# Two graph attention layers followed by a feed-forward network

A Trainium2 kernel in raw Bass, and a series of changes to it. Each change is traced through the code, then its result is given.

Each attention layer runs 16 units, several per loop trip, and a unit covers the 16 source tiles of 128 rows. For each tile the scalar engine (or the vector engine for `vector_tiles`) compares a row of scores with a threshold, the vector engine ANDs the result with `near8` into a ring of eight mask slots, and the tensor engine multiplies the masks with the packed values into eight PSUM banks. The packed values are an fp32 product split into three bf16 parts, made in turn by `build` on the vector engine and by `high` and `middle` on the scalar engine. Before the first layer's masks exist, `adj_in`, four slots of 8192 bytes per partition, occupies the same bytes from the arena's start as that layer's mask ring, eight slots of 2 × 2048 bytes. Semaphore counts order everything, with opening increments such as `MASKS0` and `MASK_SLOTS` standing for uses that precede the first unit.

## The inputs

The reference program's inputs, by name, type and shape:

~~~text
x: float32 [2048, 512]
adj: float32 [2048, 2048]
L0_gnn_W_seq: float32 [512, 512]
L0_gnn_a1: float32 [32]
L0_gnn_a2: float32 [32]
L0_gnn_W_out: float32 [512, 512]
L0_gnn_b_out: float32 [512]
L1_gnn_W: float32 [8, 512, 64]
L1_gnn_a1: float32 [8, 64]
L1_gnn_a2: float32 [8, 64]
L1_gnn_W1: float32 [256, 512]
L1_gnn_b1: float32 [256]
L1_gnn_W2: float32 [128, 256]
L1_gnn_b2: float32 [128]
L1_gnn_W3: float32 [256, 128]
L1_gnn_b3: float32 [256]
L1_gnn_W4: float32 [512, 256]
L1_gnn_b4: float32 [512]
~~~

## The kernel

This version passes the check below. Parts that the changes do not touch are left out, as marked.

~~~python
from contextlib import ExitStack
import concourse.bass as bass
from concourse import mybir
ds = bass.ds
P = 128
N = 2048
D = 512
T = N // P
KT = D // P
PARTS = 3
UNITS = 16
MASK_SLOTS = 8
STEP_SLOTS = 6
AHEAD = 3
NORM_AT = (6, 8, 10, 12)
THR_AT, HIGH_AT, MIDDLE_AT, BUILD_AT = 9, 10, 13, (4, 11, 15)
BANKS = 8
FIRST_SHARES = 2
EARLY = 3
ADJ_SLOTS = 4
MASKS0 = 2 * T
BIG = 2.0 ** 80
TIE = 60.0
MINUS8 = 0xB8B8B8B8
LIFT = 64.0
EPS = 1e-5
def slot_rounds(count, slots):
    rounds = -(-count // slots)
    slot = [i for r in range(rounds) for i in range(count // rounds + (r < count % rounds))]
    last = [max(j for j in range(i - count, i) if slot[j % count] == slot[i]) for i in range(count)]
    return slot, last
class Layer:
    def __init__(self, name, heads, body_units, vector_tiles, whole_tiles):
        self.name = name
        self.H = heads
        self.DH = D // heads
        self.C = self.DH + 1
        self.W = heads * N // UNITS
        self.NI = self.W // P
        self.per_bank = self.NI // BANKS
        self.UH = UNITS // heads
        self.PT = T // self.UH
        self.TILE = 2 * PARTS * self.C
        self.SB = body_units
        self.Q = UNITS // body_units
        self.vector_tiles = vector_tiles
        self.whole_tiles = whole_tiles
        self.scalar_tiles = [t for t in range(T) if t not in vector_tiles]
        self.step_slot, self.step_last = slot_rounds(len(self.scalar_tiles) * body_units, STEP_SLOTS)
    def head(self, q, s):
        return self.SB // self.UH * q + s // self.UH
    def pack_slot(self, s):
        return s // self.UH % 2
    def share(self, s):
        return slice(self.half(s) * self.PT, (self.half(s) + 1) * self.PT)
    def half(self, s):
        return s % self.UH
L0 = Layer("l0", 16, 2, (4, 9, 14), (0, 2, 4, 5, 6, 8, 10, 12, 14))
L1 = Layer("l1", 8, 4, (), ())
LAYERS = (L0, L1)
def gat_kernel(nc, xT, x, adjT, w_seq, a1_0, a2_0, w_out, b_out, w_heads, a1_1, a2_1,
               w1T, b1, w2T, b2, w3T, b3, w4T, b4, out, rows, x1_keep):
    dt = mybir.dt
    ALU = mybir.AluOpType
    ACT = mybir.ActivationFunctionType
    X = mybir.AxisListType.X
    f32, bf16, f8, u32 = dt.float32, dt.bfloat16, dt.float8e4, dt.uint32
    RMAX = bass.bass_isa.ReduceOp.max
    ctx = ExitStack()
    with ctx:
        def sb(name, shape, dtype):
            return ctx.enter_context(nc.sbuf_tensor(name, shape, dtype))
        def sem(name):
            return ctx.enter_context(nc.semaphore(name))
# ... lines 75 to 98 left out
        BB = sb("BB", [P, T * 16 * 2], f32)
# ... lines 100 to 110 left out
        rstd = sb("rstd", [P, T], f32)
        RING0, ROW0 = 0, MASK_SLOTS * 2 * L0.W
        PACK0 = ROW0 + 2 * 4 * L0.W
        RING1, ROW1 = 0, MASK_SLOTS * 2 * L1.W
        PACK1 = ROW1 + 2 * 4 * L1.W
        ARENA = PACK0 + 2 * 2 * T * L0.TILE
        ROW_AT = {"l0": ROW0, "l1": ROW1}
        PACK_AT = {"l0": PACK0, "l1": PACK1}
# ... lines 119 to 125 left out
        TMP = T * D
# ... lines 127 to 133 left out
        psum = ctx.enter_context(nc.psum_tensor("psum", [P, BANKS, 512], f32))
# ... lines 135 to 146 left out
        S = {}
# ... lines 148 to 185 left out
        def bb(lay):
            return BB[:, 0:T * lay.H * 2].rearrange("p (t h m) -> p t h m", t=T, m=2)
        def wv(lay):
            return ww[:, 0:T * lay.H * 2].rearrange("p (h t m) -> p h t m", t=T, m=2)
        def thrv(lay):
            return thr[:, 0:T * lay.H * 2].rearrange("p (h m t) -> p h m t", t=T, m=2)
        def abv(lay):
            return ab[:, 0:T * 2 * lay.H].rearrange("p (t c) -> p t c", t=T)
        def prodv(lay):
            return prod[:, 0:lay.PT * 2 * lay.C].rearrange("p (t m c) -> p t m c", t=lay.PT, m=2)
        def width(tiles):
            return tiles.stop - tiles.start
        def masks(lay, slot, m):
            o = (slot * 2 + m) * lay.W
            return flat.bitcast(f8)[:, o:o + lay.W]
        def row(lay, slot):
            o = ROW_AT[lay.name] // 4 + slot * lay.W
            return flat[:, o:o + lay.W]
        def pack(lay, slot):
            o = PACK_AT[lay.name] // 2 + slot * T * lay.TILE
            return flat.bitcast(bf16)[:, o:o + T * lay.TILE].rearrange(
                "p (t m r c) -> p t m r c", t=T, m=2, r=PARTS)
        def bank_out(lay, it, m0, m1):
            c = PARTS * lay.C
            o = (it % lay.per_bank) * 2 * c
            return psum[:, it // lay.per_bank, o + m0 * c:o + m1 * c]
        def near(lay, s, t):
            return near8[:, t, lay.half(s) * lay.W:(lay.half(s) + 1) * lay.W]
        def v_bank(lay, t):
            return 6 if lay is L1 and t < 8 else 4 + t % 3
        BLOCK = 3
        FREED = T - BLOCK
        block = ctx.enter_context(nc.Block())
        @block.sync
        def _(sp):
            def store_rows(lay):
                sp.wait_ge(S[lay.name, "scores_copied"], 4)
                sp.dma_start(rows[0:lay.H, :], scT[0:lay.H, :]).then_inc(S[lay.name, "a_rows_out"], 16)
            def load_row(lay, q, s):
                units = rows[0:lay.H, :].rearrange("h (g n) -> (h g) n", g=lay.UH)
                sp.dma_start(row(lay, s), units[ds(2 * q + s, 1), :].partition_broadcast(P))\
                    .then_inc(S[lay.name, f"row_loaded{s}"], 16)
            def first_rows(lay):
                sp.wait_ge(S[lay.name, "a_rows_out"], 16)
                for s in range(2):
                    load_row(lay, 0, s)
            def later_rows(lay):
                with sp.Fori(1, UNITS // 2, 1) as q:
                    for s in range(2):
                        sp.wait_ge(S[lay.name, "masks_made"], 2 * T * q + (T * s - T + MASKS0))
                        load_row(lay, q, s)
            sp.dma_start(w_proj[:, 0, :, :], w_seq.rearrange("(k p) n -> p k n", p=P)).then_inc(w_in[0], 16)
            for v, src in enumerate((a1_0, a2_0)):
                sp.dma_start(a_bc[:, v, 0:L0.DH], src.partition_broadcast(P)).then_inc(a_in[0], 16)
            for c in range(4):
                sp.dma_start(featT[:, 4 * c:4 * c + 4, :, :].rearrange("p t k n -> p (t k n)"),
                             xT[:, c, :]).then_inc(x_in[c], 16)
            for t in range(T):
                if t >= ADJ_SLOTS:
                    sp.wait_ge(adj_made, t - ADJ_SLOTS + 1)
                sp.dma_start(adj_in[:, t % ADJ_SLOTS, :], adjT[t * P:(t + 1) * P, :])\
                    .then_inc(adj_in_done[t % ADJ_SLOTS], 16)
# ... lines 248 to 252 left out
                if t == 7:
                    store_rows(L0)
                if t == 13:
                    sp.wait_ge(S["l1", "wa_made"], 1)
                    first_rows(L0)
            for dst, src in ((b_out_sb[:, :], b_out.partition_broadcast(P)),
                             (b1_sb[:, :], b1), (b2_sb[:, :], b2), (b3_sb[:, :], b3)):
                sp.dma_start(dst, src).then_inc(const_in, 16)
            sp.wait_ge(S["l0", "v_ready"], T)
            sp.dma_start(w_proj[:, 0, :, :], w_out.rearrange("(k p) n -> p k n", p=P)).then_inc(w_in[2], 16)
            later_rows(L0)
            sp.wait_ge(S["l0", "acc_ready"], BANKS * UNITS)
            for t in range(T):
                if t >= 2:
                    sp.wait_ge(resid_in[t % 2], 16 * (t // 2))
                sp.dma_start(resid[:, t, :], x[t * P:(t + 1) * P, :]).then_inc(resid_in[t % 2], 16)
            with sp.Fori(0, T // 2, 1) as q:
                for s in range(2):
                    sp.wait_ge(x1_made, 2 * q + (s + 1))
                    sp.dma_start(x1_keep[ds(2 * q + s, 1), :, :].rearrange("o p d -> p (o d)"),
                                 resid[:, ds(2 * q + s, 1), :].rearrange("p o d -> p (o d)"))\
                        .then_inc(x1_out, 16)
            store_rows(L1)
            sp.wait_ge(x1_out, 16 * T)
            sp.wait_ge(x1_turned, T)
            first_rows(L1)
            sp.wait_ge(S["l1", "v_ready"], T)
            for dst, src in ((w1_sb, w1T.rearrange("(k p) n -> p k n", p=P)),
# ... lines 281 to 284 left out
                sp.dma_start(dst, src).then_inc(net_in, 16)
            later_rows(L1)
            sp.wait_ge(S["l1", "acc_ready"], BANKS * UNITS)
            for t in range(T):
                if t >= 2:
# ... lines 290 to 310 left out
        def _(act):
            def exps(lay):
                n = lay.name
                act.wait_ge(S[n, "exps_ready"], 2)
                nc.scalar.activation(BB[:, 0:T * lay.H * 2], BB[:, 0:T * lay.H * 2], ACT.Exp)\
                    .then_inc(S[n, "exps_made"], 1)
                nc.scalar.activation(ww[:, 0:T * lay.H * 2], ww[:, 0:T * lay.H * 2], ACT.Exp)\
                    .then_inc(S[n, "exps_made"], 1)
            def copy_v(lay, t):
                act.wait_ge(S[lay.name, "v_ready"], t + 1)
                nc.scalar.activation(vals[:, t, :], psum[:, v_bank(lay, t), :], ACT.Copy)\
                    .then_inc(S[lay.name, "v_copied"], 1)
            def high(lay, slot, tiles, n_made):
                act.wait_ge(S[lay.name, "x_made"], n_made)
                nc.scalar.activation(pack(lay, slot)[:, tiles, :, 0, :], prodv(lay)[:, 0:width(tiles)],
                                     ACT.Copy).then_inc(S[lay.name, "hi_made"], 1)
            def middle(lay, slot, tiles, n_made):
                act.wait_ge(S[lay.name, "r_made"], n_made)
                nc.scalar.activation(pack(lay, slot)[:, tiles, :, 1, :], prodv(lay)[:, 0:width(tiles)],
                                     ACT.Copy).then_inc(S[lay.name, "mid_made"], 1)
            def compares(lay, v_left):
                n = lay.name
                mine = lay.scalar_tiles
                def compare(q, s, c):
                    t = mine[c]
                    use = c + s * len(mine)
                    last = lay.step_last[use]
                    last_tile = last // len(mine) * T + mine[last % len(mine)]
                    act.wait_ge(S[n, "masks_made"],
                                T * lay.SB * q + (last_tile + 1 + MASKS0))
                    act.sem_inc(act_gate, 1)
                    nc.scalar.activation(steps[:, lay.step_slot[use], 0:lay.W],
                                         row(lay, s % 2), ACT.Sigmoid,
                                         bias=thr_unit[:, s % 2, 0, t:t + 1], scale=BIG, saturate=False)\
                        .then_inc(S[n, "step_made"], 1)
                def unit_in(q, s):
                    act.wait_ge(S[n, f"row_loaded{s % 2}"], 16 * (lay.SB // 2) * q + 16 * (s // 2 + 1))
                    act.wait_ge(S[n, "thr_made"], lay.SB * q + (s + 1))
                def unit(q, s, build, done=0):
                    if not done:
                        unit_in(q, s)
                    nxt = s + lay.UH
                    args = (lay, lay.pack_slot(nxt), lay.share(s), lay.SB * q + (s + 1 + FIRST_SHARES))
                    for c, t in enumerate(mine):
                        if c >= done:
                            compare(q, s, c)
                        if build and t == HIGH_AT:
                            if lay.half(s) == 0 and not (isinstance(q, int) and q == 0 and s == 0):
                                act.wait_ge(S[n, "acc_ready"], BANKS * lay.SB * q + BANKS * s)
                            high(*args)
                        if build and t == MIDDLE_AT:
                            middle(*args)
                early = len([t for t in mine if t < EARLY])
                middle_of = v_left[len(v_left) - early - 1]
                for t in v_left:
                    if t == middle_of:
                        high(lay, 0, slice(0, T // 2), 1)
                        middle(lay, 0, slice(0, T // 2), 1)
                        unit_in(0, 0)
                    if t > middle_of:
                        compare(0, 0, t - middle_of - 1)
                    copy_v(lay, t)
                high(lay, 0, slice(T // 2, T), 2)
                middle(lay, 0, slice(T // 2, T), 2)
                for s in range(lay.SB):
                    unit(0, s, True, early if s == 0 else 0)
                with act.Fori(1, lay.Q - 1, 1) as q:
                    for s in range(lay.SB):
                        unit(q, s, True)
                for s in range(lay.SB):
                    unit(lay.Q - 1, s, s < lay.SB - lay.UH)
            for t in range(8):
                copy_v(L0, t)
            exps(L0)
            act.wait_ge(S["l0", "a_rows_out"], 16)
            compares(L0, range(8, T))
            for t in range(-1, T + 6):
                if 0 <= t + 1 < T:
                    act.wait_ge(h_turned, t + 2)
                    nc.scalar.activation(hT[:, (t + 1) % 2, :, :],
                                         psum[:, (t + 1) % 2, :].rearrange("p (k n) -> p k n", k=KT),
                                         ACT.Copy).then_inc(h_copied, 1)
                if t >= 4 and t % 4 == 0 and t <= T:
                    g = t // 4 - 1
                    act.wait_ge(var_made, g + 1)
# ... lines 396 to 404 left out
                if 0 <= t - 7 < 8:
                    copy_v(L1, t - 7)
            for t in range(8, 11):
                copy_v(L1, t)
            exps(L1)
            act.wait_ge(S["l1", "a_rows_out"], 16)
            act.wait_ge(x1_out, 16 * T)
            compares(L1, range(11, T))
            def enc_exp(t):
                act.wait_ge(min_made, t + 1)
                nc.scalar.activation(yb[:, t % 2, :], yb[:, t % 2, :], ACT.Exp).then_inc(exp_made, 1)
            def enc_copy(t):
                act.wait_ge(e_turned, t + 1)
                nc.scalar.activation(encT[:, t // 4 % 2, :, t % 4 * P:(t % 4 + 1) * P],
                                     psum[:, t % 2, :].rearrange("p (k n) -> p k n", k=KT),
                                     ACT.Copy).then_inc(e_copied, 1)
            def relu(c, i, dst, bank, bias):
                act.wait_ge(h_ready, 5 * c + i + 1)
                nc.scalar.activation(dst, psum[:, bank, :], ACT.Relu, bias=bias).then_inc(h_made, 1)
# ... lines 424 to 453 left out
        def _(dve):
            ordered = [0]
            def link(ins):
                ordered[0] += 1
                ins.then_inc(dve_order, 1)
                dve.wait_ge(dve_order, ordered[0])
            def scores_of_weights(lay, i, between=lambda: None):
                dve.wait_ge(w_in[i], 16)
                dve.wait_ge(a_in[i], 32)
                length = lay.DH if lay is L0 else D
                groups = KT * D // length
                for v in range(2):
                    link(nc.vector.tensor_tensor(
                        wprod.rearrange("p (g l) -> p g l", l=length),
                        w_proj[:, i, :, :].rearrange("p k n -> p (k n)").rearrange("p (g l) -> p g l", l=length),
                        a_bc[:, 2 * i + v, 0:length].unsqueeze(1).broadcast_to([P, groups, length]), ALU.mult))
                    last = nc.vector.tensor_reduce(
                        wa[:, i, :, v * lay.H:(v + 1) * lay.H],
                        wprod.rearrange("p (k h d) -> p k h d", k=KT, d=lay.DH), X, ALU.add)
                    if v == 0:
                        link(last)
                        between()
                    else:
                        last.then_inc(S[lay.name, "wa_made"], 1)
            def copy_scores(lay, c):
                n = lay.name
                dve.wait_ge(S[n, "scores_ready"], c + 1)
                nc.vector.tensor_copy(scT[0:2 * lay.H, c * 512:(c + 1) * 512], psum[0:2 * lay.H, 7, :])\
                    .then_inc(S[n, "scores_copied"], 1)
            def factors(lay):
                n, H = lay.name, lay.H
                dve.wait_ge(S[n, "ab_ready"], 1)
                link(nc.vector.tensor_copy(ab[:, 0:T * 2 * H], psum[:, 3, 0:T * 2 * H]))
                a_v, b_v = abv(lay)[:, :, 0:H], abv(lay)[:, :, H:2 * H]
                nc.vector.tensor_reduce(bmax_part[:, 0:H], b_v.rearrange("p t h -> p h t"), X, ALU.max)\
                    .then_inc(S[n, "bmax_part_made"], 1)
                thr_t = thrv(lay).rearrange("p h m t -> p m t h")
                nc.vector.tensor_scalar(thr_t[:, 0], b_v, BIG, TIE, ALU.mult, ALU.add)
                link(nc.vector.tensor_scalar(thr_t[:, 1], b_v, -1.0, None, ALU.mult))
                dve.wait_ge(S[n, "bmax_made"], 1)
                tv = tmp[:, 0:T * H].rearrange("p (t h) -> p t h", t=T)
                tw = tmp2[:, 0:T * H].rearrange("p (t h) -> p t h", t=T)
                bm = bmax[:, 0:H].unsqueeze(1).broadcast_to([P, T, H])
                nc.vector.tensor_tensor(tv, b_v, bm, ALU.subtract)
                link(nc.vector.tensor_tensor(tw, a_v, bm, ALU.add))
                nc.vector.tensor_scalar(bb(lay)[:, :, :, 0], tv, 1.0, LIFT, ALU.mult, ALU.add)
                nc.vector.tensor_scalar(bb(lay)[:, :, :, 1], tv, 0.2, LIFT, ALU.mult, ALU.add)\
                    .then_inc(S[n, "exps_ready"], 1)
                w_t = wv(lay).rearrange("p h t m -> p m t h")
                nc.vector.tensor_scalar(w_t[:, 0], tw, 0.8, 0.0, ALU.mult, ALU.min)
                nc.vector.tensor_scalar(w_t[:, 1], tw, -0.8, 0.0, ALU.mult, ALU.min)\
                    .then_inc(S[n, "exps_ready"], 1)
            def convert_adj(t):
                s = t % ADJ_SLOTS
                dve.wait_ge(adj_in_done[s], 16 * (t // ADJ_SLOTS + 1))
                nc.vector.tensor_scalar(near8[:, t, :], adj_in[:, s, :], 0.0, -1.0, ALU.is_gt, ALU.mult,
                                        saturate=False).then_inc(adj_made, 1)
            def enc_min(t):
                if t >= 2:
                    dve.wait_ge(enc_made, t - 1)
                nc.vector.tensor_scalar(yb[:, t % 2, :], feat[:, t, :], 0.0, None, ALU.min)\
                    .then_inc(min_made, 1)
            def enc_end(t):
                dve.wait_ge(exp_made, t + 1)
                nc.vector.scalar_tensor_tensor(out=feat[:, t, :], in0=yb[:, t % 2, :], scalar=-1.0,
                                               in1=feat[:, t, :], op0=ALU.add, op1=ALU.max)\
                    .then_inc(enc_made, 1)
            def enc(c):
                for t in range(4 * c, 4 * c + 4):
                    enc_min(t)
                    if t > 4 * c:
                        enc_end(t - 1)
                enc_end(4 * c + 3)
            def attention(lay):
                n = lay.name
                mine, theirs = lay.vector_tiles, lay.scalar_tiles
                SB, UH = lay.SB, lay.UH
                def thresholds(q, s):
                    nc.vector.tensor_copy(
                        thr_unit[:, s % 2, :, :],
                        thrv(lay)[:, ds(lay.head(q, s), 1), :, :].rearrange("p o m t -> p (o m) t"))\
                        .then_inc(S[n, "thr_made"], 1)
                def build(head, slot, tiles, made, step):
                    dst = pack(lay, slot)[:, tiles]
                    src = prodv(lay)[:, 0:width(tiles)]
                    if step == 0:
                        if not (isinstance(made, int) and made == 1):
                            dve.wait_ge(S[n, "lo_made"], made - 1)
                        b_h = bb(lay)[:, tiles, ds(head, 1), :].rearrange("p t o m -> p t (o m)")
                        v_h = vals[:, tiles, ds(head * lay.DH, lay.DH)]
                        nc.vector.tensor_tensor(
                            src[:, :, :, 0:lay.DH],
                            v_h.unsqueeze(2).broadcast_to([P, width(tiles), 2, lay.DH]),
                            b_h.unsqueeze(3).broadcast_to([P, width(tiles), 2, lay.DH]), ALU.mult)
                        nc.vector.tensor_copy(src[:, :, :, lay.DH], b_h)\
                            .then_inc(S[n, "x_made"], 1)
                    elif step == 1:
                        dve.wait_ge(S[n, "hi_made"], made)
                        nc.vector.tensor_tensor(src, src, dst[:, :, :, 0, :], ALU.subtract)\
                            .then_inc(S[n, "r_made"], 1)
                    else:
                        dve.wait_ge(S[n, "mid_made"], made)
                        nc.vector.tensor_tensor(dst[:, :, :, 2, :], src, dst[:, :, :, 1, :],
                                                ALU.subtract).then_inc(S[n, "lo_made"], 1)
                def mask(q, s, t):
                    slot = t % MASK_SLOTS
                    first = isinstance(q, int) and q == 0 and s == 0
                    if t in mine:
                        last_tile = T * s + (mine[mine.index(t) - 1] - (T if t == mine[0] else 0))
                        dve.wait_ge(S[n, "masks_made"], T * SB * q + (last_tile + 1 + MASKS0))
                        dve.sem_inc(dve_gate, 1)
                    if t < MASK_SLOTS and t + MASK_SLOTS >= FREED:
                        if not first:
                            dve.wait_ge(S[n, "acc_ready"], BANKS * SB * q + BANKS * s)
                    else:
                        done = max(BLOCK, t - MASK_SLOTS + 1) if t >= MASK_SLOTS \
                            else t + MASK_SLOTS + 1 - FREED
                        dve.wait_ge(S[n, "mask_slots_free"],
                                    SB * FREED * q + (FREED * s + done + MASK_SLOTS))
                    if t in mine:
                        c = mine.index(t)
                        dve.sem_inc(dve_gate, 1)
                        nc.vector.tensor_scalar(step_v[:, 0:lay.W], row(lay, s % 2),
                                                thr_unit[:, s % 2, 1, t:t + 1],
                                                None, ALU.is_ge, saturate=False)\
                            .then_inc(S[n, "compare_made"], 1)
                        dve.wait_ge(S[n, "compare_made"], SB * len(mine) * q + (len(mine) * s + c + 1))
                        src = step_v[:, 0:lay.W]
                    else:
                        c = theirs.index(t)
                        dve.wait_ge(S[n, "step_made"], SB * len(theirs) * q + (len(theirs) * s + c + 1))
                        src = steps[:, lay.step_slot[c + s * len(theirs)], 0:lay.W]
                    last = nc.vector.tensor_tensor(masks(lay, slot, 0).bitcast(u32), src.bitcast(u32),
                                                   near(lay, s, t).bitcast(u32), ALU.bitwise_and)
                    if t not in lay.whole_tiles:
                        last = nc.vector.scalar_tensor_tensor(
                            out=masks(lay, slot, 1).bitcast(u32), in0=src.bitcast(u32), scalar=MINUS8,
                            in1=near(lay, s, t).bitcast(u32), op0=ALU.bitwise_xor, op1=ALU.bitwise_and)
                    last.then_inc(S[n, "masks_made"], 1)
                c = PARTS * lay.C
                per = lay.per_bank * 2
                def drain_bank(q, s, b):
                    dve.wait_ge(S[n, "acc_ready"], SB * BANKS * q + (BANKS * s + b + 1))
                    nc.vector.tensor_reduce(
                        num[:, b * per * lay.C:(b + 1) * per * lay.C].rearrange("p (g c) -> p g c", c=lay.C),
                        psum[:, b, 0:per * c].rearrange("p (g r c) -> p g c r", g=per, r=PARTS),
                        X, ALU.add).then_inc(S[n, "acc_free"], 1)
                def normalise(q, s, step):
                    size = lay.NI * lay.C
                    nv = num[:, 0:2 * size].rearrange("p (t m c) -> p t m c", t=lay.NI, m=2)
                    dn = den[:, 0:size].rearrange("p (t c) -> p t c", t=lay.NI)
                    rc = rec[:, 0:lay.NI]
                    tiles = slice(lay.half(s) * lay.NI, (lay.half(s) + 1) * lay.NI)
                    if step == 0:
                        dve.wait_ge(S[n, "acc_free"], SB * BANKS * q + (BANKS * s + 2 * BANKS))
                        w = wv(lay)[:, ds(lay.head(q, s), 1), tiles, :].rearrange("p o t m -> p (o t) m")
                        nc.vector.tensor_tensor(nv, nv, w.unsqueeze(3).broadcast_to([P, lay.NI, 2, lay.C]),
                                                ALU.mult).then_inc(S[n, "norm_order"], 1)
                        return
                    dve.wait_ge(S[n, "norm_order"], 3 * SB * q + (3 * s + step))
                    if step == 1:
                        nc.vector.tensor_tensor(dn, nv[:, :, 0, :], nv[:, :, 1, :], ALU.subtract)\
                            .then_inc(S[n, "norm_order"], 1)
                    elif step == 2:
                        nc.vector.reciprocal(rc, dn[:, :, lay.DH]).then_inc(S[n, "norm_order"], 1)
                    else:
# ... lines 620 to 622 left out
                            ALU.mult).then_inc(S[n, "hid_made"], 1)
                def unit(q, s, last=False):
                    first = isinstance(q, int) and q == 0 and s == 0
                    before = (q, s - 1) if s else (q - 1, SB - 1)
                    dve.wait_ge(S[n, f"row_loaded{s % 2}"], 16 * (SB // 2) * q + 16 * (s // 2 + 1))
                    share = s + UH
                    for t in range(EARLY if first else 0, T):
                        if t == AHEAD and not first:
                            for b in range(BANKS):
                                drain_bank(*before, b)
                        mask(q, s, t)
                        if not first and t in NORM_AT:
                            normalise(*before, NORM_AT.index(t))
                        if t == THR_AT and not (last and s == SB - 1):
                            thresholds(*((q, s + 1) if s + 1 < SB else (q + 1, 0)))
                        if t in BUILD_AT and not (last and share >= SB):
                            build(lay.head(q, share), lay.pack_slot(share), lay.share(s),
                                  SB * q + (s + 1 + FIRST_SHARES), BUILD_AT.index(t))
                dve.sem_inc(S[n, "masks_made"], MASKS0)
                dve.sem_inc(S[n, "acc_free"], BANKS)
                dve.wait_ge(S[n, "exps_made"], 2)
                thresholds(0, 0)
                dve.wait_ge(S[n, "v_copied"], T // 2)
                for step in range(3):
                    build(0, 0, slice(0, T // 2), 1, step)
                dve.wait_ge(S[n, "thr_made"], 1)
                dve.wait_ge(S[n, "row_loaded0"], 16)
                for t in range(EARLY):
                    mask(0, 0, t)
                dve.wait_ge(S[n, "v_copied"], T)
                for step in range(3):
                    build(0, 0, slice(T // 2, T), 2, step)
                for s in range(SB):
                    unit(0, s)
                with dve.Fori(1, lay.Q - 1, 1) as q:
                    for s in range(SB):
                        unit(q, s)
                for s in range(SB):
                    unit(lay.Q - 1, s, True)
                if lay is L1:
                    dve.wait_ge(S[n, "hid_made"], UNITS - 1)
                    enc(0)
                for b in range(BANKS):
                    drain_bank(lay.Q - 1, SB - 1, b)
                for step in range(4):
                    normalise(lay.Q - 1, SB - 1, step)
            scores_of_weights(L0, 0)
            def convert(first, end):
                for t in range(first, end):
                    convert_adj(t)
            for c, end in enumerate((1, 3, 5, 7)):
                copy_scores(L0, c)
                convert(max(end - 2, 0), end)
            factors(L0)
            convert(7, 9)
            scores_of_weights(L1, 1, lambda: convert(9, 11))
            convert(11, T)
            attention(L0)
            dve.wait_ge(const_in, 64)
            def y_of(t):
                dve.wait_ge(o_ready, t + 1)
                nc.vector.tensor_tensor(yb[:, t % 2, :], psum[:, 2 + t % 2, :], b_out_sb[:, :], ALU.add)\
                    .then_inc(y_made, 1)
                dve.wait_ge(y_made, t + 1)
                nc.vector.tensor_scalar(eb[:, t % 2, :], yb[:, t % 2, :], 0.0, None, ALU.min)\
                    .then_inc(m_made, 1)
            def stat(t):
                link(nc.vector.bn_stats(stats[:, t % 2, :], resid[:, t, :]))
                return nc.vector.bn_aggr(mv[:, t, :], stats[:, t % 2, :])
            def z_of(t):
                s = t % 2
                dve.wait_ge(e_made, t + 1)
                nc.vector.scalar_tensor_tensor(out=eb[:, s, :], in0=eb[:, s, :], scalar=-1.0, in1=yb[:, s, :],
                                               op0=ALU.add, op1=ALU.max).then_inc(z_order, 1)
                dve.wait_ge(z_order, t + 1)
                dve.wait_ge(resid_in[s], 16 * (t // 2 + 1))
                link(nc.vector.tensor_tensor(resid[:, t, :], eb[:, s, :], resid[:, t, :], ALU.add))
                link(stat(t))
            def variances(g, made):
                nc.vector.tensor_scalar(std[:, 4 * g:4 * g + 4], mv[:, 4 * g:4 * g + 4, 1], EPS, None, ALU.add)\
                    .then_inc(made, 1)
            def normed(g, back, made):
                dve.wait_ge(back, g + 1)
                link(nc.vector.reciprocal(rstd[:, 4 * g:4 * g + 4], std[:, 4 * g:4 * g + 4]))
                for t in range(4 * g, 4 * g + 4):
                    nc.vector.tensor_scalar(resid[:, t, :], resid[:, t, :], mv[:, t, 0:1], rstd[:, t:t + 1],
                                            ALU.subtract, ALU.mult).then_inc(made, 1)
            for t in range(T + 1):
                if t < T:
                    y_of(t)
                if t >= 1:
                    z_of(t - 1)
                if t >= 4 and t % 4 == 0:
                    variances(t // 4 - 1, var_made)
                if t >= 5 and t % 4 == 1:
                    normed((t - 5) // 4, std_made, x1_made)
                if t >= 11 and t % 4 == 3:
                    copy_scores(L1, (t - 11) // 4)
            normed(3, std_made, x1_made)
            copy_scores(L1, 2)
            copy_scores(L1, 3)
            factors(L1)
            dve.wait_ge(x1_out, 16 * T)
            dve.wait_ge(x1_turned, T)
            attention(L1)
            def bias_residual(t):
                dve.wait_ge(x1_back[t % 2], 16 * (t // 2 + 1))
                nc.vector.tensor_tensor(resid[:, t, :], resid[:, t, :], b4_sb, ALU.add)\
                    .then_inc(res_biased, 1)
            def final(t):
                s = t % 2
                dve.wait_ge(f_ready, t + 1)
                dve.wait_ge(res_biased, t + 1)
                nc.vector.tensor_tensor(resid[:, t, :], psum[:, 7 if s else 6, :], resid[:, t, :], ALU.add)\
                    .then_inc(f_read, 1)
                dve.wait_ge(f_read, t + 1)
                link(stat(t))
            dve.wait_ge(S["l1", "hid_made"], UNITS)
            dve.wait_ge(net_in, 80)
            for c in range(5):
                if c < 3:
                    enc(c + 1)
                if c < 4:
# ... lines 746 to 755 left out
        def _(pe):
            def score_chunk(lay, c):
                i = LAYERS.index(lay)
                if c:
                    pe.wait_ge(S[lay.name, "scores_copied"], c)
                for k in range(KT):
                    last = nc.tensor.matmul(psum[0:2 * lay.H, 7, :].rearrange("p (t n) -> p t n", t=4),
                                            wa[:, i, k, 0:2 * lay.H], featT[:, 4 * c:4 * c + 4, k, :],
                                            start=(k == 0), stop=(k == KT - 1))
                last.then_inc(S[lay.name, "scores_ready"], 1)
            def turn_scores(lay):
                H = lay.H
                pe.wait_ge(S[lay.name, "scores_copied"], 4)
                for t in range(T):
                    last = nc.tensor.transpose(psum[:, 3, t * 2 * H:(t + 1) * 2 * H],
                                               scT[0:2 * H, t * P:(t + 1) * P], ident[0:2 * H, 0:2 * H])
                last.then_inc(S[lay.name, "ab_ready"], 1)
            def v_of(lay, t):
                i = LAYERS.index(lay)
                ahead = 1 if lay is L1 and t <= 8 else 3
                if t >= ahead and not (lay is L1 and t in (9, 10)):
                    pe.wait_ge(S[lay.name, "v_copied"], t - ahead + 1)
                for k in range(KT):
                    last = nc.tensor.matmul(psum[:, v_bank(lay, t), :], featT[:, t, k, :],
                                            w_proj[:, i, k, :], start=(k == 0), stop=(k == KT - 1))
                last.then_inc(S[lay.name, "v_ready"], 1)
            def attention(lay):
                n = lay.name
                SB = lay.SB
                pe.wait_ge(S[n, "v_copied"], T)
                pe.wait_ge(S[n, "bmax_part_made"], 1)
                pe.sem_inc(S[n, "mask_slots_free"], MASK_SLOTS)
                def masks_wait(q, s, t):
                    pe.wait_ge(S[n, "masks_made"],
                               T * SB * q + (T * s + t + 1 + MASKS0))
                    pe.sem_inc(pe_gate, 1)
                def products(s, t, it):
                    at = slice(it * P, (it + 1) * P)
                    first = t == 0 and it % lay.per_bank == 0
                    src = pack(lay, lay.pack_slot(s))[:, t].rearrange("p m r c -> p m (r c)")
                    if t in lay.whole_tiles:
                        nc.tensor.matmul(bank_out(lay, it, 0, 2),
                                         masks(lay, t % MASK_SLOTS, 0)[:, at],
                                         src.rearrange("p m c -> p (m c)"),
                                         start=first, stop=(t == T - 1), skip_group_check=True)
                        return nc.tensor.matmul(bank_out(lay, it, 1, 2), near(lay, s, t)[:, at],
                                                src[:, 1, :], start=False, stop=(t == T - 1),
                                                skip_group_check=True)
                    for m in range(2):
                        last = nc.tensor.matmul(bank_out(lay, it, m, m + 1),
                                                masks(lay, t % MASK_SLOTS, m)[:, at], src[:, m, :],
                                                start=(first and m == 0), stop=(t == T - 1),
                                                skip_group_check=True)
                    return last
                with pe.Fori(0, lay.Q, 1) as q:
                    for s in range(SB):
                        pe.wait_ge(S[n, "lo_made"], SB * q + (lay.UH * (s // lay.UH) + FIRST_SHARES))
                        pe.sem_inc(pe_gate, 1)
                        masks_wait(q, s, BLOCK - 1)
                        for b in range(BANKS):
                            pe.wait_ge(S[n, "acc_free"], SB * BANKS * q + (BANKS * s + b + 1))
                            pe.sem_inc(pe_gate, 1)
                            for t in range(BLOCK):
                                for it in range(b * lay.per_bank, (b + 1) * lay.per_bank):
                                    last = products(s, t, it)
                        last.then_inc(S[n, "mask_slots_free"], BLOCK)
                        for t in range(BLOCK, T - BLOCK):
                            masks_wait(q, s, t)
                            for it in range(lay.NI):
                                last = products(s, t, it)
                            last.then_inc(S[n, "mask_slots_free"], 1)
                        masks_wait(q, s, T - 1)
                        for b in range(BANKS):
                            for t in range(T - BLOCK, T):
                                for it in range(b * lay.per_bank, (b + 1) * lay.per_bank):
                                    last = products(s, t, it)
                            last.then_inc(S[n, "acc_ready"], 1)
            def turn(t, bank, src):
                for k in range(KT):
                    last = nc.tensor.transpose(psum[:, bank, k * P:(k + 1) * P],
                                               src[:, t, k * P:(k + 1) * P], ident[:, :])
                return last
            pe.wait_ge(w_in[0], 16)
            pe.wait_ge(x_in[0], 16)
# ... lines 840 to 852 left out
            pe.wait_ge(S["l0", "hid_made"], UNITS)
            pe.wait_ge(S["l0", "acc_free"], BANKS * UNITS + BANKS)
            pe.wait_ge(w_in[2], 16)
            for t in range(-1, T + 6):
# ... lines 857 to 886 left out
            attention(L1)
            pe.wait_ge(S["l1", "acc_free"], BANKS * UNITS + 2)
            def turn_enc(t):
                pe.wait_ge(enc_made, t + 1)
                if t >= 2:
                    pe.wait_ge(e_copied, t - 1)
                turn(t, t % 2, feat).then_inc(e_turned, 1)
# ... lines 894 to 902 left out
            for t in range(4):
                turn_enc(t)
            pe.wait_ge(S["l1", "acc_free"], BANKS * UNITS + BANKS)
            pe.wait_ge(net_in, 80)
            for c in range(4):
# ... lines 908 to 935 left out
def kernel(x, adj, L0_gnn_W_seq, L0_gnn_a1, L0_gnn_a2, L0_gnn_W_out, L0_gnn_b_out, L1_gnn_W, L1_gnn_a1,
# ... lines 937 to 941 left out
    def flat(a, *shape):
        return np.ascontiguousarray(np.asarray(a)).reshape(*shape)
    def turned(a):
        return np.ascontiguousarray(np.asarray(a).T)
    def columns(a, n):
        return np.ascontiguousarray(np.asarray(a).reshape(n, 128).T)
# ... lines 948 to 961 left out
    args = [nc.dram_tensor(n, a.shape, mb.dt.from_np(a.dtype), kind="ExternalInput").ap()
            for n, a in arrays.items()]
    out = nc.dram_tensor("out", (T, P, D), mb.dt.float32, kind="ExternalOutput").ap()
    rows = nc.dram_tensor("rows", (16, N), mb.dt.float32).ap()
    x1_keep = nc.dram_tensor("x1_keep", (T, P, D), mb.dt.float32).ap()
# ... lines 967 to 970 left out
~~~

## The check

Each version is built for the chip and then run in the instruction-level simulator with its race detector on. The run must end, and the outputs must be finite and agree with the reference within bounds. A version can fail by a data race (a PSUM bank conflict among them), a semaphore race, a deadlock, NaN or inf, wrong values, a read of memory that it has not written, or a refusal by the build. The simulator fills memory that was never written with NaN and refuses most reads of bytes that still belong to an earlier tile.

## Change 1, to the kernel above

~~~diff
--- before.py
+++ after.py
@@ -562,9 +562,10 @@
                         last_tile = T * s + (mine[mine.index(t) - 1] - (T if t == mine[0] else 0))
                         dve.wait_ge(S[n, "masks_made"], T * SB * q + (last_tile + 1 + MASKS0))
                         dve.sem_inc(dve_gate, 1)
-                    if t < MASK_SLOTS and t + MASK_SLOTS >= FREED:
-                        if not first:
-                            dve.wait_ge(S[n, "acc_ready"], BANKS * SB * q + BANKS * s)
+                    if first and t < MASK_SLOTS:
+                        pass
+                    elif t < MASK_SLOTS and t + MASK_SLOTS >= FREED:
+                        dve.wait_ge(S[n, "acc_ready"], BANKS * SB * q + BANKS * s)
                     else:
                         done = max(BLOCK, t - MASK_SLOTS + 1) if t >= MASK_SLOTS \
                             else t + MASK_SLOTS + 1 - FREED
~~~

The change makes `mask` skip its slot wait for the first `MASK_SLOTS` tiles of a layer's first unit and leaves the other waits in place. Two things are to be checked: whether nothing still uses the bytes behind `masks` when those tiles are written without waiting for `mask_slots_free`, and whether the waits from tile `MASK_SLOTS` on still count the slots that `products` has released.

In `L0` the ring's bytes held `adj_in`. Each `convert_adj` waits for its own load, so all 16 loads have landed once `convert(11, T)` is through. `thresholds(0, 0)` is issued after it, and `dve.wait_ge(S[n, "thr_made"], 1)` precedes the first `mask`. VectorE's queue is strict FIFO (the Trainium skill, PSUM page), so those reads are over. In `L1` the last `drain_bank` of `L0` has waited for `acc_ready` at 128, behind every product, and before `attention(L1)` `dve.wait_ge(x1_out, 16 * T)` ends the stores from `resid` and `dve.wait_ge(x1_turned, T)`, by its name, the transposes that read it. No product of the same layer has yet used a slot, and `products` reads one only after `masks_wait`.

`mask_slots_free` starts with 8 from the tensor engine and gains `BLOCK`, 3, then 1 for each of tiles 3 to 12, 13 per unit. Tiles 8 to 10 wait for 11, tile 11 for 12, tile 15 for 16, which is the release of tile 7. In the next unit tile 0 waits for 17, the release of tile 8, and tiles 5 to 7 wait for `acc_ready` at 8. The skipped waits consumed nothing, so every later count still names the slot's last reader.

Verdict: it passes the check.

Result: the version passed the check.

## Change 2, to the kernel above

~~~diff
--- before.py
+++ after.py
@@ -15,7 +15,8 @@
 NORM_AT = (6, 8, 10, 12)
 THR_AT, HIGH_AT, MIDDLE_AT, BUILD_AT = 9, 10, 13, (4, 11, 15)
 BANKS = 8
-FIRST_SHARES = 2
+FIRST_PARTS = (slice(0, T // 2), slice(T // 2, T - 2), slice(T - 2, T))
+FIRST_SHARES = len(FIRST_PARTS)
 EARLY = 3
 ADJ_SLOTS = 4
 MASKS0 = 2 * T
@@ -360,18 +361,21 @@
                             high(*args)
                         if build and t == MIDDLE_AT:
                             middle(*args)
+                def first_parts(i):
+                    high(lay, 0, FIRST_PARTS[i], i + 1)
+                    middle(lay, 0, FIRST_PARTS[i], i + 1)
                 early = len([t for t in mine if t < EARLY])
-                middle_of = v_left[len(v_left) - early - 1]
                 for t in v_left:
-                    if t == middle_of:
-                        high(lay, 0, slice(0, T // 2), 1)
-                        middle(lay, 0, slice(0, T // 2), 1)
+                    c = t - (T - 1 - early)
+                    if c == 0:
+                        first_parts(0)
                         unit_in(0, 0)
-                    if t > middle_of:
-                        compare(0, 0, t - middle_of - 1)
+                    if 0 <= c < early:
+                        compare(0, 0, c)
                     copy_v(lay, t)
-                high(lay, 0, slice(T // 2, T), 2)
-                middle(lay, 0, slice(T // 2, T), 2)
+                    if t == T - 2:
+                        first_parts(1)
+                first_parts(2)
                 for s in range(lay.SB):
                     unit(0, s, True, early if s == 0 else 0)
                 with act.Fori(1, lay.Q - 1, 1) as q:
@@ -524,7 +528,7 @@
                     if t > 4 * c:
                         enc_end(t - 1)
                 enc_end(4 * c + 3)
-            def attention(lay):
+            def attention(lay, part):
                 n = lay.name
                 mine, theirs = lay.vector_tiles, lay.scalar_tiles
                 SB, UH = lay.SB, lay.UH
@@ -638,20 +642,25 @@
                         if t in BUILD_AT and not (last and share >= SB):
                             build(lay.head(q, share), lay.pack_slot(share), lay.share(s),
                                   SB * q + (s + 1 + FIRST_SHARES), BUILD_AT.index(t))
-                dve.sem_inc(S[n, "masks_made"], MASKS0)
-                dve.sem_inc(S[n, "acc_free"], BANKS)
-                dve.wait_ge(S[n, "exps_made"], 2)
-                thresholds(0, 0)
-                dve.wait_ge(S[n, "v_copied"], T // 2)
-                for step in range(3):
-                    build(0, 0, slice(0, T // 2), 1, step)
+                def start():
+                    dve.sem_inc(S[n, "masks_made"], MASKS0)
+                    dve.sem_inc(S[n, "acc_free"], BANKS)
+                    dve.wait_ge(S[n, "exps_made"], 2)
+                    thresholds(0, 0)
+                    dve.wait_ge(S[n, "v_copied"], T // 2)
+                    for step in range(3):
+                        build(0, 0, FIRST_PARTS[0], 1, step)
+                if part == "start":
+                    start()
+                    return
                 dve.wait_ge(S[n, "thr_made"], 1)
                 dve.wait_ge(S[n, "row_loaded0"], 16)
                 for t in range(EARLY):
                     mask(0, 0, t)
-                dve.wait_ge(S[n, "v_copied"], T)
-                for step in range(3):
-                    build(0, 0, slice(T // 2, T), 2, step)
+                for i in (1, 2):
+                    dve.wait_ge(S[n, "v_copied"], FIRST_PARTS[i].stop)
+                    for step in range(3):
+                        build(0, 0, FIRST_PARTS[i], i + 1, step)
                 for s in range(SB):
                     unit(0, s)
                 with dve.Fori(1, lay.Q - 1, 1) as q:
@@ -676,8 +685,11 @@
             factors(L0)
             convert(7, 9)
             scores_of_weights(L1, 1, lambda: convert(9, 11))
-            convert(11, T)
-            attention(L0)
+            convert(11, 13)
+            attention(L0, "start")
+            convert(13, T)
+            dve.wait_ge(adj_made, T)
+            attention(L0, "units")
             dve.wait_ge(const_in, 64)
             def y_of(t):
                 dve.wait_ge(o_ready, t + 1)
@@ -724,7 +736,8 @@
             factors(L1)
             dve.wait_ge(x1_out, 16 * T)
             dve.wait_ge(x1_turned, T)
-            attention(L1)
+            attention(L1, "start")
+            attention(L1, "units")
             def bias_residual(t):
                 dve.wait_ge(x1_back[t % 2], 16 * (t // 2 + 1))
                 nc.vector.tensor_tensor(resid[:, t, :], resid[:, t, :], b4_sb, ALU.add)\
~~~

The change splits the first head's build into three parts and `attention` on the vector engine into two calls, with `convert(13, T)` between them for `L0`. Two things are to be checked: whether `first_parts(1)`, placed before the last `copy_v`, waits on nothing that itself needs `v_copied` at `T`, and whether the `adj_made` wait orders the last `convert_adj` calls before the first masks.

For `L0`, `early` is 3, so `c` is 0 at tile 12 and the scalar engine issues the three early compares at tiles 12, 13 and 14. After `copy_v(lay, 14)` it enters `first_parts(1)`, whose `high` waits for `x_made` at 2. `v_copied` is then 15. The second `x_made` comes from `build(0, 0, FIRST_PARTS[1], 2, 0)`, which the vector engine issues after `mask(0, 0, t)` for tiles 0 to 2.

Tile 0 takes the `else` branch, since 0 + 8 is below `FREED` at 13. There `done` is 0 + 8 + 1 - 13 = -4, so the wait is for `mask_slots_free` at 4. Its first increment is the tensor engine's `MASK_SLOTS`, behind `pe.wait_ge(S[n, "v_copied"], T)`. The sixteenth `v_copied` is `copy_v(lay, 15)`, behind `first_parts(1)`. The tensor engine holds at 15 of 16, the scalar engine at `x_made` 1 of 2, the vector engine at 0 of 4.

The `adj_made` wait holds: sixteen `convert_adj` calls raise it to `T` before the first mask. The circle stays closed.

Verdict: it deadlocks.

Result: the version deadlocked.

~~~text
DeadlockException: Deadlock detected!
simulate(): machine quiescent with 11 timeline(s) still parked — deadlock:
  Core 0: PE waits for ACT, ACT waits for DVE, DVE waits for PE.
  The program has branches, so an instruction said to be still to come may never run.
  Core 0: PE is stuck at I-4992 (EventSemaphore, just after kernel.py:792): l0_v_copied (Sem131) is 15 and must be >= 16. ACT I-377 (Activation, kernel.py:322) would add 1, but comes 2 instructions after I-373, where ACT is stuck.
  Core 0: ACT is stuck at I-373 (Activation, kernel.py:326): l0_x_made (Sem132) is 1 and must be >= 2. DVE I-1888 (TensorCopy, kernel.py:552) would add 1, but comes 9 instructions after I-1876, where DVE is stuck; 6 more instructions would add to it.
[cut]
~~~

## Change 3, on top of change 1

~~~diff
--- before.py
+++ after.py
@@ -15,7 +15,8 @@
 NORM_AT = (6, 8, 10, 12)
 THR_AT, HIGH_AT, MIDDLE_AT, BUILD_AT = 9, 10, 13, (4, 11, 15)
 BANKS = 8
-FIRST_SHARES = 2
+FIRST_PARTS = (slice(0, T // 2), slice(T // 2, T - 2), slice(T - 2, T))
+FIRST_SHARES = len(FIRST_PARTS)
 EARLY = 3
 ADJ_SLOTS = 4
 MASKS0 = 2 * T
@@ -360,18 +361,21 @@
                             high(*args)
                         if build and t == MIDDLE_AT:
                             middle(*args)
+                def first_parts(i):
+                    high(lay, 0, FIRST_PARTS[i], i + 1)
+                    middle(lay, 0, FIRST_PARTS[i], i + 1)
                 early = len([t for t in mine if t < EARLY])
-                middle_of = v_left[len(v_left) - early - 1]
                 for t in v_left:
-                    if t == middle_of:
-                        high(lay, 0, slice(0, T // 2), 1)
-                        middle(lay, 0, slice(0, T // 2), 1)
+                    c = t - (T - 1 - early)
+                    if c == 0:
+                        first_parts(0)
                         unit_in(0, 0)
-                    if t > middle_of:
-                        compare(0, 0, t - middle_of - 1)
+                    if 0 <= c < early:
+                        compare(0, 0, c)
                     copy_v(lay, t)
-                high(lay, 0, slice(T // 2, T), 2)
-                middle(lay, 0, slice(T // 2, T), 2)
+                    if t == T - 2:
+                        first_parts(1)
+                first_parts(2)
                 for s in range(lay.SB):
                     unit(0, s, True, early if s == 0 else 0)
                 with act.Fori(1, lay.Q - 1, 1) as q:
@@ -524,7 +528,7 @@
                     if t > 4 * c:
                         enc_end(t - 1)
                 enc_end(4 * c + 3)
-            def attention(lay):
+            def attention(lay, part):
                 n = lay.name
                 mine, theirs = lay.vector_tiles, lay.scalar_tiles
                 SB, UH = lay.SB, lay.UH
@@ -650,9 +654,10 @@
                 dve.wait_ge(S[n, "row_loaded0"], 16)
                 for t in range(EARLY):
                     mask(0, 0, t)
-                dve.wait_ge(S[n, "v_copied"], T)
-                for step in range(3):
-                    build(0, 0, slice(T // 2, T), 2, step)
+                for i in (1, 2):
+                    dve.wait_ge(S[n, "v_copied"], FIRST_PARTS[i].stop)
+                    for step in range(3):
+                        build(0, 0, FIRST_PARTS[i], i + 1, step)
                 for s in range(SB):
                     unit(0, s)
                 with dve.Fori(1, lay.Q - 1, 1) as q:
@@ -677,8 +682,11 @@
             factors(L0)
             convert(7, 9)
             scores_of_weights(L1, 1, lambda: convert(9, 11))
-            convert(11, T)
-            attention(L0)
+            convert(11, 13)
+            attention(L0, "start")
+            convert(13, T)
+            dve.wait_ge(adj_made, T)
+            attention(L0, "units")
             dve.wait_ge(const_in, 64)
             def y_of(t):
                 dve.wait_ge(o_ready, t + 1)
@@ -725,7 +733,8 @@
             factors(L1)
             dve.wait_ge(x1_out, 16 * T)
             dve.wait_ge(x1_turned, T)
-            attention(L1)
+            attention(L1, "start")
+            attention(L1, "units")
             def bias_residual(t):
                 dve.wait_ge(x1_back[t % 2], 16 * (t // 2 + 1))
                 nc.vector.tensor_tensor(resid[:, t, :], resid[:, t, :], b4_sb, ALU.add)\
~~~

The change builds the first head in three parts on the scalar engine, gives the vector engine's `attention` a `part` argument, and calls it twice per layer. Two things are to be checked: whether each call of `attention` runs only the work its `part` names, and whether the ranges and counts of the `build` calls match those of `first_parts`.

`attention` gains the argument `part`, but no statement of its body reads it. The opening increments, `thresholds(0, 0)`, the builds and all units remain unconditional, so `attention(L0, "start")` runs the whole layer's masks before `convert(13, T)` and the `adj_made` wait.

The builds agree with `first_parts`: `slice(0, T // 2)` equals `FIRST_PARTS[0]`, the counts are 1, 2, 3, and the `v_copied` waits are 14 and 16. So the vector engine reaches `unit(0, 0)`.

With 13 conversions issued, tile 14's load needs only `adj_made` at 11 and goes to `adj_in` slot 2, bytes 16384 to 24575. Mask tile 4 writes from 4 × 2 × 2048 = 16384. The vector engine last waited on that slot's semaphore for tile 10, at 48; tile 14 brings 64. Masks 2 and 3 overlay tile 13, whose load precedes the row loads; `row_loaded0` covers it, because a completion increment lands after an engine's earlier writes (the Trainium skill, DMA page). Tile 14's load follows those row loads, so two writes race. Mask 13's read of unconverted `near8` comes later.

Verdict: it fails with a data race.

Result: the version failed with a data race.

~~~text
RaceCondition: Single-core race (core 0)
WRITE(arena) without proper synchronization with prior op WRITE(arena) that updates adj_in_done_2 to 64, but this WRITE only waited on adj_in_done_2 >= 48. The prior op is SDMA packets on HWDGE queue of SP (qSPDynamicHW) engines 0,1,2,3,4,5,6,7,8,9,10,11,12,13,14,15 (#27 on engine 0).
Prior Instruction I-93 :  SP DMACopy wait:S[adj_made]>=11 out=[dt.float32@arena_set+4096:[[15456, 128], [1, 2048]]] in=[dt.float32@adjT_set+3670016:[[2048, 128], [1, 2048]]] queue=qSPDynamicHW mode=Copy oob_is_err=True cce_op=AluOpType.bypass single_packet=False ant_dge_precooked=True  update:S[adj_in_done_2]+=16
[cut]
~~~
